# A change to a kernel

A Trainium2 kernel in raw Bass. Each change is traced through the code before it is run; then its result is given, and at the end why.

## The inputs

The reference program's inputs, by name, type and shape:

~~~text
x: float32 [10000, 512]
src: int32 [20000]
dst: int32 [20000]
L0_gnn_W1: float32 [512, 1024]
L0_gnn_att_src1: float32 [4, 256]
L0_gnn_att_dst1: float32 [4, 256]
L0_gnn_b1: float32 [1024]
L0_gnn_W2: float32 [1024, 1024]
L0_gnn_att_src2: float32 [4, 256]
L0_gnn_att_dst2: float32 [4, 256]
L0_gnn_b2: float32 [1024]
L0_gnn_fcW: float32 [1024, 512]
L0_gnn_fcb: float32 [512]
L0_ffn_gate_w: float32 [1, 512, 8]
L0_ffn_experts: float32 [8, 512, 512]
~~~

## The kernel

This version passes the check below. Parts that the changes do not touch are left out, as marked.

~~~python
from contextlib import ExitStack
import concourse.bass as bass
from concourse import mybir
F32 = mybir.dt.float32
F32R = mybir.dt.float32r
BF16 = mybir.dt.bfloat16
I32 = mybir.dt.int32
ALU = mybir.AluOpType
ACT = mybir.ActivationFunctionType
AX = mybir.AxisListType.X
P = 128
N = 10000
E = 20000
D = 512
HEADS, HID = 4, 256
H = HEADS * HID
KD, KH = D // P, H // P
# ... lines 18 to 20 left out
TT = 84
# ... lines 22 to 25 left out
C0, C1 = 128, 32
SLOPE = 0.2
BIG = 1e30
# ... lines 29 to 32 left out
EPS_LN = 1e-5
# ... lines 34 to 41 left out
    def early(self, lag):
        return isinstance(self.n, int) and self.n < lag
def steps(eng, body, before, after=0, tiles=NT):
# ... lines 45 to 56 left out
def gnn_ffn_kernel(nc, x, src, dst, W1, att_src1, att_dst1, b1, W2, att_src2, att_dst2, b2, fcW, fcb,
                   gate_w, experts, out):
    ctx = ExitStack()
    with ctx:
# ... lines 61 to 68 left out
        xn_rows = dram("xn_rows", (N, D))
        att_rows = [dram(f"att_rows{n}", (NPAD, 2 * HEADS)) for n in (1, 2)]
        ps = [ctx.enter_context(nc.psum_tensor(f"ps{n}", [P, 1024], F32)) for n in range(4)]
        ident = sb("ident", [P, P])
        ones = sb("ones", [P, P])
        before = sb("before", [P, P])
        tile_base = sb("tile_base", [P, TT])
        node_id = sb("node_id", [P, TT])
# ... lines 77 to 91 left out
        early = ExitStack()
# ... lines 93 to 122 left out
        x_in = sbe("x_in", [P, 2, D])
        x_norm = sbe("x_norm", [P, 2, D])
# ... lines 125 to 130 left out
        xT_hi = sbe("xT_hi", [P, 2, D], F32R)
        xT_lo = sbe("xT_lo", [P, 2, D], F32R)
# ... lines 133 to 164 left out
        def sbg(name, shape, dt=F32):
            return gat.enter_context(nc.sbuf_tensor(name, shape, dt))
        ix = sbg("ix", [P, 2, 2, 2], I32)
        dst_row = sbg("dst_row", [P, 2, C0 + C1, 2], I32)
# ... lines 169 to 171 left out
        src_ok = sbg("src_ok", [P, 2, 2, 1], I32)
        near_att = sbg("near_att", [P, 2, 2, 2 * HEADS])
        near_h = [sbg(f"near_h{c}", [P, 2, H]) for c in range(2)]
        diag = [sbg("diag0", [P, HEADS, C0]), sbg("diag1", [P, HEADS, C1])]
        hot_t = sbg("hot_t", [P, 2 * P])
        miss = sbg("miss", [P, C0 + C1])
        seen = sbg("seen", [P, HEADS, C0 + C1])
        hot = sbg("hot", [P, 2, P], F32R)
        hot1 = sbg("hot1", [P, 2, P], F32R)
        top = sbg("top", [P, HEADS])
        m_top = sbg("m_top", [P, HEADS])
        x_maxima = sbg("x_maxima", [P, 2 * HEADS])
        maxima = sbg("maxima", [P, 2 * HEADS])
        e_in = sbg("e_in", [P, 2, HEADS])
        e_own = sbg("e_own", [P, 2, HEADS])
        weight = sbg("weight", [P, 2, HEADS])
        weight_own = sbg("weight_own", [P, 2, HEADS])
        msg_hi = [sbg(f"msg{c}_hi", [P, H], F32R) for c in range(2)]
# ... lines 190 to 195 stand in the diff
        act_lo = sbg("act_lo", [P, H], F32R)
        result = sbg("result", [P, 2, H])
        bias_row = sbg("bias_row", [P, H])
        m_ix = sbg("m_ix", [P, 2], I32)
        m_row = sbg("m_row", [P, P, 2], I32)
        m_small = sbg("m_small", [P, 2])
        m_src = sbg("m_src", [P, 1], I32)
        m_att = sbg("m_att", [P, 2 * HEADS])
        m_diag = sbg("m_diag", [P, HEADS, P])
        m_miss = sbg("m_miss", [P, P])
        x_ix = sbg("x_ix", [P, 2], I32)
        x_row = sbg("x_row", [P, P, 2], I32)
        x_small = sbg("x_small", [P, 3])
        x_src = sbg("x_src", [P, 1], I32)
        x_att = sbg("x_att", [P, 2 * HEADS])
        x_h = sbg("x_h", [P, H])
        x_hot_t = sbg("x_hot_t", [P, P])
# ... lines 213 to 216 left out
        fcb_row = sbg("fcb_row", [P, D])
        x_plus = sbg("x_plus", [P, D])
        ln2 = sbg("ln2", [P, 16])
        xT = sbg("xT", [P, D])
        gate_cols = sbg("gate_cols", [P, KD, EXPERTS])
        half_neg = sbg("half_neg", [P, 1])
        phase = sem("phase")
        small_in = sem("small_in")
        class Layer:
            def __init__(self, n):
                def s(name):
                    return sem(f"{name}_{n}")
                self.listed = [s("listed0"), s("listed1")]
                self.src_ready = s("src_ready")
                self.att_got = [s("att_got0"), s("att_got1")]
                self.h_got = [s("h_got0"), s("h_got1")]
                self.own_got = [s("own_got0"), s("own_got1")]
                self.diag_ready = s("diag_ready")
                self.spread = s("spread")
                self.max_ready = s("max_ready")
                self.at_edges = s("at_edges")
# ... lines 238 to 243 stand in the diff
                self.gathered_ready = s("gathered_ready")
                self.turned = s("turned")
                self.hi_ready = s("hi_ready")
                self.lo_ready = s("lo_ready")
                self.first_done = s("first_done")
                self.second_done = s("second_done")
                self.copied = s("copied")
                self.extra_read = s("extra_read")
                self.stored = [s("stored0"), s("stored1")]
                self.m_listed = s("m_listed")
                self.m_src_ready = s("m_src_ready")
                self.m_got = s("m_got")
                self.m_diag_ready = s("m_diag_ready")
                self.m_spread = s("m_spread")
                self.m_used = s("m_used")
                self.x_listed = s("x_listed")
                self.x_src_ready = s("x_src_ready")
# ... lines 261 to 269 left out
        var_ready = sem("var_ready")
        pow_ready = sem("pow_ready")
        xn2_ready = sem("xn2_ready")
        xn2_turned = sem("xn2_turned")
# ... lines 274 to 281 left out
        ew_hi = sbr("ew_hi", [P, EXPERTS, KD, D], F32R)
        ew_lo = sbr("ew_lo", [P, EXPERTS, KD, D], F32R)
        ew_in = sbr("ew_in", [P, 2, KD, D])
# ... lines 285 to 328 left out
        tT_hi = sbr("tT_hi", [P, 2, D], F32R)
        tT_lo = sbr("tT_lo", [P, 2, D], F32R)
# ... lines 331 to 350 left out
        passed = sem("passed")
# ... lines 352 to 355 left out
        def more_chunks(eng, t, body):
            count = eng.value_load(table[0:1, 1, bass.ds(t.n, 1)], min_val=0, max_val=E // P + 1)
            with eng.If(count > 0):
                before_it = eng.value_load(table[0:1, 2, bass.ds(t.n, 1)], min_val=0, max_val=E // P + 1)
# ... lines 360 to 362 left out
        def _(sp):
# ... lines 364 to 367 left out
            for n, (w, layer, piece) in enumerate(W_PIECES):
# ... lines 369 to 372 left out
                if piece == 0:
                    if layer == 1:
                        sp.wait_ge(w_lo_done, 2)
                    for m, a in enumerate(((att_src1, att_dst1), (att_src2, att_dst2))[layer]):
                        sp.dma_start(att_vec[:, m, :], a.rearrange("(o h) c -> o (h c)", o=1).to_broadcast((P, H))).then_inc(att_in[layer], 16)
            def store_h1(t):
# ... lines 379 to 382 left out
                sp.dma_start(h_rows[0][bass.ds(t.n * P, P), :], h_out[:, t.s, :]).then_inc(h1_stored[t.s], 16)
            def load_x(t):
# ... lines 385 to 389 left out
                sp.dma_start(x_in[0:rows, t.s, :], x[bass.ds(t.n * P, rows), :]).then_inc(x_got[t.s], 16)
# ... lines 391 to 398 left out
            sp.sem_inc(phase, 1)
# ... lines 400 to 406 left out
            sp.dma_start(fcb_row[:], fcb.rearrange("(o n) -> o n", o=1).to_broadcast((P, D))).then_inc(small_in, 16)
            sp.dma_start(gate_cols[:], gate_w[0].rearrange("(k p) e -> p k e", p=P)).then_inc(small_in, 16)
            sp.wait_ge(w_lo_done, len(W_PIECES) + 4)
            def gat_layer(n, L):
                sp.dma_start(bias_row[:], (b1, b2)[n].rearrange("(o n) -> o n", o=1).to_broadcast((P, H))).then_inc(bias_in, 16)
                def lists(t):
                    if t is None:
                        return
                    first = sp.value_load(table[0:1, 0, bass.ds(t.n, 1)], min_val=0, max_val=E)
                    if not t.early(2):
                        sp.wait_ge(L.max_ready, t.n - 1)
                    rows = packed[bass.ds(first, 2 * P), :]
                    sp.dma_start(ix[:, t.s, :, :], rows.rearrange("(c p) w -> p c w", p=P)).then_inc(L.listed[t.s], 16)
                    sp.dma_start(dst_row[:, t.s, :, :].rearrange("p e w -> p (e w)"),
                                 packed[bass.ds(first, C0 + C1), :].rearrange("(o e) w -> o (e w)", o=1).to_broadcast((P, 2 * (C0 + C1)))).then_inc(L.listed[t.s], 16)
                def own_rows(t):
                    if t is None:
                        return
                    if not t.early(2):
                        sp.wait_ge(L.gathered_ready, t.n - 1)
                    sp.dma_start(own[:, t.s, :], h_rows[n][bass.ds(t.n * P, P), :]).then_inc(L.own_got[t.s], 16)
                def x_rows(t):
# ... lines 429 to 435 left out
                    sp.dma_start(x_plus[0:rows, :], x[bass.ds(t.n * P, rows), :]).then_inc(x_again_got, 16)
                def more_lists(t, to, listed, used):
                    if t is None:
                        return
                    def body(v, j):
                        first = sp.value_load(table[0:1, 0, bass.ds(t.n, 1)], min_val=0, max_val=E)
                        start = nc.s_assert_within(first + j * P + (C0 + C1), 0, E + P, skip_runtime_bounds_check_because="a tile's chunks end at most a chunk past the last edge")
                        rows = packed[bass.ds(start, P), :]
                        sp.wait_ge(used, v + 1)
                        sp.dma_start(to[0][:], rows).then_inc(listed, 16)
                        sp.dma_start(to[1][:].rearrange("p e w -> p (e w)"),
                                     rows.rearrange("(o e) w -> o (e w)", o=1).to_broadcast((P, 2 * P))).then_inc(listed, 16)
                    more_chunks(sp, t, body)
                def store(t):
                    if t is None:
                        return
                    if n == 0:
                        sp.wait_ge(L.copied, 2 * (t.n + 1))
                        sp.dma_start(h_rows[1][bass.ds(t.n * P, P), :], result[:, t.s, :]).then_inc(L.stored[t.s], 16)
                    else:
                        sp.wait_ge(xn2_ready, t.n + 1)
                        rows = P if not (isinstance(t.n, int) and t.n == NT - 1) else LAST
                        sp.dma_start(out[bass.ds(t.n * P, rows), :], result[0:rows, t.s, 0:D]).then_inc(L.stored[t.s], 16)
                        sp.dma_start(xn_rows[bass.ds(t.n * P, rows), :], result[0:rows, t.s, D:2 * D]).then_inc(L.stored[t.s], 16)
# ... lines 460 to 473 left out
                sp.sem_inc(phase, 1)
# ... lines 475 to 484 left out
        def _(pool):
# ... lines 486 to 492 left out
            pool.memset(eps_col[:], EPS_LN)
            pool.iota(iota[:], pattern=[[1, P]], base=0, channel_multiplier=0, allow_small_or_imprecise_dtypes=True)
            pool.iota(tile_base[:], pattern=[[P, TT]], base=0, channel_multiplier=0, allow_small_or_imprecise_dtypes=True)
            pool.iota(node_id[:], pattern=[[P, TT]], base=0, channel_multiplier=1, allow_small_or_imprecise_dtypes=True)
            pool.drain()
            pool.affine_select(out=ident[:], in_=ident[:], compare_op=ALU.not_equal, fill=1.0, base=0,
# ... lines 499 to 509 left out
            def scatter(k, c, wait):
                slot = c % 4
                if wait is not None:
                    pool.wait_ge(scattered[slot], wait)
                    pool.sem_inc(passed, 1)
                pool.tensor_copy(pos_col[:, slot, :], e_pos[:, bass.ds(2 * k + c, 1)]).then_inc(col_copied, 1)
                pool.tensor_copy(row_col[:, slot, :], e_row[:, bass.ds(2 * k + c, 1), :].rearrange("p o w -> p (o w)")).then_inc(col_copied, 1)
                pool.wait_ge(col_copied, 2 * (2 * k + c) + 2)
                pool.sem_inc(passed, 1)
# ... lines 519 to 533 left out
            pool.memset(near_att[:], 0.0)
            pool.memset(hot_t[:], 0.0)
# ... lines 536 to 542 left out
            def gat_layer(n, L):
# ... lines 544 to 547 left out
                def spread_diag(to, terms, rows):
                    one = ident[0:rows, 0:to.shape[2]].rearrange("p (o e) -> p o e", o=1).to_broadcast((rows, HEADS, to.shape[2]))
                    return pool.tensor_tensor(to[0:rows, :, :], one, terms.rearrange("p (h o) -> p h o", o=1).to_broadcast((rows, HEADS, to.shape[2])), ALU.mult)
                def gathers(t):
                    if t is None:
                        return
                    if not t.early(2):
                        pool.wait_ge(L.msg_ready, t.n - 1)
                        pool.sem_inc(passed, 1)
                    pool.wait_ge(L.src_ready, t.n + 1)
                    pool.sem_inc(passed, 1)
                    fetch(near_att[:, t.s, 0, :], att_rows[n], src_ok[:, t.s, 0, :], L.att_got[t.s])
                    fetch(near_att[0:C1, t.s, 1, :], att_rows[n], src_ok[0:C1, t.s, 1, :], L.att_got[t.s])
                    fetch(near_h[0][:, t.s, :], h_rows[n], src_ok[:, t.s, 0, :], L.h_got[t.s])
                    fetch(near_h[1][0:C1, t.s, :], h_rows[n], src_ok[0:C1, t.s, 1, :], L.h_got[t.s])
                def diagonals(t):
                    if t is None:
                        return
                    pool.wait_ge(L.att_got[t.s], 32 * (t.h + 1))
                    if not t.early(1):
                        pool.wait_ge(L.spread, t.n)
                    pool.sem_inc(passed, 1)
                    spread_diag(diag[0], near_att[:, t.s, 0, 0:HEADS], C0)
                    spread_diag(diag[1], near_att[0:C1, t.s, 1, 0:HEADS], C1)
                    pool.sem_inc(passed, 1)
                    pool.engine_nop().then_inc(L.diag_ready, 1)
                def own_messages(t):
# ... lines 575 to 586 stand in the diff
                    fetch(m_att[:], att_rows[n], m_src[:], L.m_got)
                    pool.wait_ge(L.m_got, 16 * (v + 1))
                    pool.sem_inc(passed, 1)
                    spread_diag(m_diag, m_att[:, 0:HEADS], P).then_inc(L.m_diag_ready, 1)
                def x_body(v, j):
                    pool.wait_ge(L.x_src_ready, v + 1)
                    pool.sem_inc(passed, 1)
                    fetch(x_att[:], att_rows[n], x_src[:], L.x_got)
                    fetch(x_h[:], h_rows[n], x_src[:], L.x_got)
                def plus(t):
                    if t is None or n == 0:
                        return
                    pool.wait_ge(x_again_got, 16 * (t.n + 1))
                    if t.early(1):
                        pool.wait_ge(small_in, 32)
                    pool.sem_inc(passed, 1)
                    pool.tensor_tensor(x_plus[:], x_plus[:], fcb_row[:], ALU.add).then_inc(x_plus_ready, 1)
                def power(t):
                    if t is None or n == 0:
                        return
                    pool.wait_ge(var_ready, t.n + 1)
# ... lines 608 to 621 stand in the diff
                pool.wait_ge(phase, 10 + 5 * n)
            gat_layer(0, layers[0])
            gat_layer(1, layers[1])
            pool.memset(ones_b[:], 1.0)
            pool.memset(zeros_r[:], 0.0)
            pool.memset(zero_rb[:], 0.0)
            pool.memset(bit[:], 1 << (FLOAT_BITS - 1))
            pool.memset(found[:], 0)
            pool.tensor_copy(before_b[:], before[:])
            pool.iota(expert_of[:], pattern=[[1, EXPERTS], [0, BLOCKS]], base=0, channel_multiplier=0)
            pool.tensor_scalar(outside[:], node_id[:, 0:NT], float(N), None, ALU.is_ge)
            pool.tensor_scalar(inside[:], node_id[:, NT - 1:NT], float(N), None, ALU.is_lt)
            pool.tensor_scalar(outside_neg[:], node_id[:, NT - 1:NT], float(N), -BIG, ALU.is_ge, ALU.mult)
            pool.tensor_scalar(past_end[:], node_id[:, 0:1], float(LAST_ROWS), None, ALU.is_ge)
            pool.tensor_scalar(tile_no[:], tile_base[:, 0:NT], 1.0 / P, None, ALU.mult)
            pool.drain().then_inc(consts, 1)
            for e in range(EXPERTS):
                pool.wait_ge(ew_hi_done, e + 1)
                pool.tensor_tensor(ew_lo[:, e, :, :], ew_in[:, e % 2, :, :], ew_hi[:, e, :, :].bitcast(F32), ALU.subtract).then_inc(ew_lo_done, 1)
            tokens_end = pool.to_reg(N - 1)
            pool.wait_ge(ew_lo_done, EXPERTS)
            def fetch(t):
                if t is None:
                    return
                if not t.early(2):
                    pool.wait_ge(tok_turned, t.n - 1)
                    pool.sem_inc(passed, 1)
                pool.wait_ge(fetch_ready, t.n + 1)
                pool.sem_inc(passed, 1)
# ... lines 651 to 653 left out
            def add(t):
# ... lines 655 to 660 left out
                pool.sem_inc(passed, 1)
# ... lines 662 to 669 left out
        def _(act):
# ... lines 671 to 704 left out
            def gat_layer(n, L):
                def by_head(to, rows, h, w):
                    for m in range(HEADS):
                        act.activation(to[0:rows, m * HID:(m + 1) * HID], h[0:rows, m * HID:(m + 1) * HID], ACT.Copy, scale=w[0:rows, m:m + 1])
# ... lines 709 to 721 left out
                def copy_out(t, half):
# ... lines 723 to 727 left out
                    act.activation(result[:, t.s, half * 512:half * 512 + 512], ps[0][:, half * 512:half * 512 + 512], ACT.Copy).then_inc(L.copied, 1)
                def messages(t):
                    if t is None:
                        return
                    act.wait_ge(L.e_ready, t.n + 1)
# ... lines 733 to 735 left out
                    act.activation(weight_own[:, t.s, :], e_own[:, t.s, :], ACT.Exp)
                    for c in range(2):
                        act.activation(weight[:, c, :], e_in[:, c, :], ACT.Exp, bias=drop[:, t.s, c:c + 1])
                    act.drain()
                    act.activation(weight_own[:, t.s, :], weight_own[:, t.s, :], ACT.Copy, scale=self_count[:, bass.ds(t.n, 1)])
                    by_head(msg_hi[0], C0, near_h[0][:, t.s, :], weight[:, 0, :])
                    act.drain().then_inc(L.weighed, 1)
                    by_head(msg_hi[1], C1, near_h[1][:, t.s, :], weight[:, 1, :])
                    act.drain().then_inc(L.weighed, 1)
# ... lines 745 to 792 left out
            def scale(t):
# ... lines 794 to 801 left out
                act.activation(y_tok[:, t.s, :], ps[2 * t.s][:, 0:512], ACT.Copy, scale=factor[:, bass.ds(t.n, 1), :].rearrange("p o w -> p (o w)")).then_inc(y_ready, 1)
# ... lines 803 to 807 left out
        def _(pe):
# ... lines 809 to 868 left out
            def gat_layer(n, L):
                w_hi, w_lo = ((wB_hi, wB_lo), (wA_hi, wA_lo))[n]
                width = (H, D)[n]
                pe.sem_inc(L.x_used, 1)
                def turn(t):
                    if t is None:
                        return
                    pe.wait_ge(L.gathered_ready, t.n + 1)
                    if not t.early(1):
                        pe.wait_ge(L.lo_ready, t.n)
                    for k in range(KH):
                        mm = pe.transpose(ps[1][:, k * P:(k + 1) * P], gathered[:, k * P:(k + 1) * P], ident[:])
                    mm.then_inc(L.turned, 1)
                def sums(t, after):
# ... lines 883 to 890 left out
                    add(C0, hot[:, t.s, :], (msg_hi[0], msg_lo[0]), True, False)
                    if after is not None:
                        pe.wait_ge(L.e_ready, after.n + 1)
# ... lines 894 to 904 left out
                    add(C1, hot1[0:C1, t.s, :], (msg_hi[1], msg_lo[1]), False, True)
                    pe.matmul(by_node, hot1[0:C1, t.s, :].bitcast(F32), weight[0:C1, 1, :], start=False, stop=True).then_inc(L.summed, 1)
                def spread(t):
# ... lines 908 to 912 left out
                    elif not t.early(1):
                        pe.wait_ge(L.e_ready, 1)
# ... lines 915 to 918 left out
                    pe.matmul(ps[3][:, 640:640 + HEADS * C1], ones[0:C1, :], diag[1][0:C1, :, :].rearrange("p h e -> p (h e)"),
# ... lines 920 to 924 left out
                def at_edges(t):
# ... lines 926 to 928 left out
                    for c in range(2):
                        mm = pe.matmul(ps[3][:, 520 + 8 * c:528 + 8 * c], hot_t[:, c * P:(c + 1) * P], maxima[:], start=True, stop=True)
                    mm.then_inc(L.at_edges, 1)
# ... lines 932 to 954 left out
                def gate_turn(t):
# ... lines 956 to 960 left out
                    for k in range(KD):
                        mm = pe.transpose(ps[0][:, 512 + k * P:512 + (k + 1) * P], result[:, t.s, D + k * P:D + (k + 1) * P], ident[:])
# ... lines 963 to 973 left out
                def step(s):
# ... lines 975 to 977 left out
                    at_edges(s(2))
# ... lines 979 to 1031 left out
            def product(t):
                if t is None:
                    return
                expert = pe.value_load(expert_of[0:1, bass.ds(t.n, 1)], min_val=0, max_val=EXPERTS - 1)
# ... lines 1036 to 1039 left out
                for k in range(KD):
                    a = slice(k * P, (k + 1) * P)
                    hi, lo = (w[:, bass.ds(expert, 1), k, :].rearrange("p o n -> p (o n)") for w in (ew_hi, ew_lo))
# ... lines 1043 to 1051 left out
        def _(dve):
            dve.wait_ge(edges_in, 64)
            dve.wait_ge(consts, 1)
            dve.tensor_tensor(e_other[:], e_src[:], e_dst[:], ALU.not_equal)
# ... lines 1056 to 1067 left out
            dve.tensor_tensor(e_count[:], e_count[:], e_other[:], ALU.subtract)
# ... lines 1069 to 1074 left out
            for n, (w, layer, piece) in enumerate(W_PIECES):
# ... lines 1076 to 1079 left out
                for m in range(2):
                    row = att_vec[:, m, :].rearrange("p (o n) -> p o n", o=1).to_broadcast((P, 2, H))
# ... lines 1082 to 1088 left out
                dve.tensor_tensor(wa_lo[layer][:, 2 * piece:2 * piece + 2, :], wa_f[:, 2 * piece:2 * piece + 2, :],
                                  wa_hi[layer][:, 2 * piece:2 * piece + 2, :].bitcast(F32), ALU.subtract)
                dve.wait_ge(w_hi_done, n + 1)
                dve.tensor_tensor(lo[:, cols], stage[:, n % 2, :], hi[:, cols].bitcast(F32), ALU.subtract)
                dve.drain().then_inc(w_lo_done, 1)
            def statistics(t):
# ... lines 1095 to 1097 left out
                dve.bn_stats(ln_stats[:, t.s, :], x_in[:, t.s, :])
                dve.drain()
                dve.bn_aggr(ln_mv[:, t.s, :], ln_stats[:, t.s, :]).then_inc(mv_ready, 1)
            def one_hots(t):
# ... lines 1102 to 1105 left out
                for u in range(2):
                    j, slot = bass.ds(2 * t.n + u, 1), 2 * t.s + u
# ... lines 1108 to 1111 left out
            def normalise(t):
# ... lines 1113 to 1115 left out
                dve.reciprocal(ln_rstd[:, t.s, :], ln_std[:, t.s, :])
                dve.drain()
                dve.scalar_tensor_tensor(ln_step[:, t.s, :], ln_mv[:, t.s, 1:2], EPS_LN, ln_rstd[:, t.s, :], ALU.add, ALU.mult)
# ... lines 1119 to 1127 left out
                dve.tensor_scalar(x_norm[:, t.s, :], x_in[:, t.s, :], ln_mv[:, t.s, 0:1], ln_rstd[:, t.s, 0:1],
                                  ALU.subtract, ALU.mult).then_inc(xn_ready, 1)
            def low(t):
# ... lines 1131 to 1133 left out
                dve.tensor_tensor(xT_lo[:, t.s, :], ps[1][:, t.s * 512:t.s * 512 + 512], xT_hi[:, t.s, :].bitcast(F32),
                                  ALU.subtract).then_inc(xlo_ready, 1)
            def right(t):
# ... lines 1137 to 1142 left out
                dve.tensor_reduce(att[0][:, bass.ds(t.n, 1), :].rearrange("p o a -> p (o a)"), ps[3][:, 512:528].rearrange("p (v a) -> p a v", v=2), AX, ALU.add)
# ... lines 1144 to 1159 left out
            dve.tensor_scalar(loops_i[:], tile_sum[0:1, :], float(P - 1 - C0 - C1), 0.0, ALU.add, ALU.max)
            dve.drain()
            dve.tensor_tensor(table[:, 0, :], tile_scan[0:1, :], tile_sum[0:1, :], ALU.subtract)
# ... lines 1163 to 1168 left out
            dve.tensor_tensor(table[:, 2, :], loops_scan[:], loops_f[:], ALU.subtract)
            dve.drain().then_inc(table_done, 1)
            dve.drain().then_inc(phase, 1)
            dve.wait_ge(phase, 5)
            for n in range(4):
                dve.wait_ge(w_hi_done, len(W_PIECES) + n + 1)
                dve.tensor_tensor(wA_lo[:, n * 1024:(n + 1) * 1024], own[:, n % 2, :], wA_hi[:, n * 1024:(n + 1) * 1024].bitcast(F32), ALU.subtract).then_inc(w_lo_done, 1)
            dve.wait_ge(small_in, 32)
            dve.wait_ge(consts, 2)
            def gat_layer(n, L):
                dve.sem_inc(L.m_used, 1)
                dve.wait_ge(bias_in, 16 * (n + 1))
                def low(t):
                    if t is None:
                        return
                    dve.wait_ge(L.hi_ready, t.n + 1)
                    dve.scalar_tensor_tensor(act_lo[:], ps[1][:], 0.0, act_hi[:].bitcast(F32), ALU.max, ALU.subtract).then_inc(L.lo_ready, 1)
                def leaky(to, a):
# ... lines 1187 to 1192 stand in the diff
                    dve.drain()
                    dve.tensor_scalar(off_tile[:, t.s, :], at_tile[:, t.s, :], float(P), float(NOWHERE), ALU.is_ge, ALU.mult)
                    dve.tensor_scalar(drop[:, t.s, :], at_tile[:, t.s, :], float(P), -BIG, ALU.is_ge, ALU.mult)
                    dve.drain()
                    dve.tensor_tensor(src_ok[:, t.s, :, :].rearrange("p c o -> p (c o)"), ix[:, t.s, :, 0], off_tile[:, t.s, :], ALU.add).then_inc(L.src_ready, 1)
                def keep_maxima(t):
                    if t is None:
                        return
                    dve.tensor_copy(x_maxima[:], maxima[:])
                def masks(t):
                    if t is None:
                        return
# ... lines 1205 to 1225 stand in the diff
                        dve.tensor_scalar(m_small[:, 0:1], m_ix[:].bitcast(F32)[:, 1:2], tile_base[:, bass.ds(t.n, 1)], None, ALU.subtract)
                        dve.tensor_scalar(m_miss[:], m_row[:].bitcast(F32)[:, :, 1], node_id[:, bass.ds(t.n, 1)], None, ALU.is_equal)
                        dve.drain()
                        dve.tensor_scalar(m_small[:, 1:2], m_small[:, 0:1], float(P), float(NOWHERE), ALU.is_ge, ALU.mult)
                        dve.tensor_scalar(m_miss[:], m_miss[:], 1.0, BIG, ALU.subtract, ALU.mult)
                        dve.drain()
                        dve.tensor_tensor(m_src[:], m_ix[:, 0:1], m_small[:, 1:2], ALU.add).then_inc(L.m_src_ready, 1)
                        dve.wait_ge(L.m_spread, v + 1)
                        dve.tensor_tensor(seen[:, :, 0:P], ps[3][:, 0:512].rearrange("p (h e) -> p h e", h=HEADS),
                                          m_miss[:].rearrange("p (o e) -> p o e", o=1).to_broadcast((P, HEADS, P)), ALU.add)
                        dve.drain()
                        dve.tensor_reduce(m_top[:], seen[:, :, 0:P], AX, ALU.max)
                        dve.drain()
                        dve.tensor_tensor(top[:], top[:], m_top[:], ALU.max)
                        dve.drain().then_inc(L.m_used, 1)
                    more_chunks(dve, t, m_body)
                    dve.tensor_tensor(e_own[:, t.s, :], mine[:, 0:HEADS], mine[:, HEADS:2 * HEADS], ALU.add)
                    dve.tensor_tensor(top[:], top[:], mine[:, HEADS:2 * HEADS], ALU.add)
                    dve.tensor_copy(maxima[:, HEADS:2 * HEADS], mine[:, HEADS:2 * HEADS])
                    dve.drain()
                    leaky(maxima[:, 0:HEADS], top[:])
                    leaky(e_own[:, t.s, :], e_own[:, t.s, :])
# ... lines 1248 to 1263 stand in the diff
                    for c, rows in ((0, C0), (1, C1)):
                        dve.wait_ge(L.weighed, 2 * t.n + 1 + c)
                        for m in range(HEADS):
                            cols = slice(m * HID, (m + 1) * HID)
                            dve.scalar_tensor_tensor(msg_lo[c][0:rows, cols], near_h[c][0:rows, t.s, cols], weight[0:rows, c, m:m + 1],
                                                     msg_hi[c][0:rows, cols].bitcast(F32), ALU.mult, ALU.subtract)
                    dve.drain().then_inc(L.msg_ready, 1)
                def x_body_of(t):
                    def x_body(v, j):
                        dve.wait_ge(L.x_listed, 32 * (v + 1))
                        dve.tensor_scalar(x_small[:, 0:1], x_ix[:].bitcast(F32)[:, 1:2], tile_base[:, bass.ds(t.n, 1)], None, ALU.subtract)
                        dve.tensor_scalar(x_hot_t[:], x_row[:].bitcast(F32)[:, :, 1], node_id[:, bass.ds(t.n, 1)], None, ALU.is_equal)
                        dve.drain()
                        dve.tensor_scalar(x_hot[:], iota[:], x_small[:, 0:1], None, ALU.is_equal)
                        dve.tensor_scalar(x_small[:, 1:2], x_small[:, 0:1], float(P), float(NOWHERE), ALU.is_ge, ALU.mult)
                        dve.tensor_scalar(x_small[:, 2:3], x_small[:, 0:1], float(P), -BIG, ALU.is_ge, ALU.mult)
                        dve.drain()
                        dve.tensor_tensor(x_src[:], x_ix[:, 0:1], x_small[:, 1:2], ALU.add)
                        dve.drain().then_inc(L.x_src_ready, 1)
                        dve.wait_ge(L.x_at_edges, v + 1)
                        dve.wait_ge(L.x_got, 32 * (v + 1))
                        dve.tensor_tensor(x_e[:], x_att[:, 0:HEADS], ps[3][:, HEADS:2 * HEADS], ALU.add)
                        dve.drain()
                        leaky(x_e[:], x_e[:])
                        dve.drain()
                        dve.tensor_tensor(x_e[:], x_e[:], ps[3][:, 0:HEADS], ALU.subtract).then_inc(L.x_e_ready, 1)
                    return x_body
                def denominators(t):
                    if t is None:
# ... lines 1293 to 1311 stand in the diff
                        return
                    dve.wait_ge(L.second_done, t.n + 1)
                    dve.tensor_reduce(att[1][:, bass.ds(t.n, 1), :].rearrange("p o a -> p (o a)"), ps[3][:, 536:552].rearrange("p (v a) -> p a v", v=2), AX, ALU.add).then_inc(L.extra_read, 1)
                def gate_terms(t):
                    if t is None or n == 0:
                        return
                    dve.wait_ge(gates_done, t.n + 1)
                    dve.tensor_copy(gates[:, bass.ds(t.n, 1), :].rearrange("p o a -> p (o a)"), ps[3][:, 544:552]).then_inc(L.extra_read, 1)
                def residual(t):
                    if t is None or n == 0:
                        return
                    dve.wait_ge(L.second_done, t.n + 1)
                    dve.wait_ge(x_plus_ready, t.n + 1)
                    if not t.early(2):
# ... lines 1326 to 1353 stand in the diff
                    residual(s(-1))
# ... lines 1355 to 1370 stand in the diff
                dve.wait_ge(phase, 10 + 5 * n)
            gat_layer(0, layers[0])
            gat_layer(1, layers[1])
            dve.wait_ge(consts, 3)
            dve.tensor_scalar(work[:], gates[:], GATE_MIN, None, ALU.max)
            dve.drain().then_inc(to_log, 1)
            dve.wait_ge(from_log, 1)
            def by_token(a):
                return a.rearrange("p (t o) -> p t o", o=1).to_broadcast((P, NT, EXPERTS))
            def by_expert(a):
                return a.rearrange("p (o e) -> p o e", o=1).to_broadcast((P, NT, EXPERTS))
            def mask_outside():
                dve.drain()
                dve.tensor_scalar(logp[:, NT - 1, :], logp[:, NT - 1, :], outside_neg[:, 0:1], None, ALU.add)
                dve.drain()
            mask_outside()
            for i in range(SINKHORN_ITERS):
# ... lines 1388 to 1395 left out
                dve.tensor_tensor(work[:], logp[:], by_expert(col_a[:]), ALU.subtract).then_inc(to_log, 1)
# ... lines 1397 to 1401 left out
                dve.tensor_tensor(logp[:], logp[:], by_expert(col_a[:]), ALU.subtract)
# ... lines 1403 to 1405 left out
                dve.tensor_tensor(work[:], logp[:], by_token(row_a[:]), ALU.subtract).then_inc(to_log, 1)
# ... lines 1407 to 1411 left out
                dve.tensor_tensor(logp[:], logp[:], by_token(row_a[:]), ALU.subtract)
# ... lines 1413 to 1416 left out
            dve.tensor_scalar(prob[:, NT - 1, :], prob[:, NT - 1, :], inside[:, 0:1], outside[:, NT - 1:NT], ALU.mult, ALU.subtract)
# ... lines 1418 to 1436 left out
            def ranks(within, whole):
# ... lines 1438 to 1442 left out
                dve.tensor_tensor(work[:], scan[:], work[:], ALU.subtract)
# ... lines 1444 to 1478 left out
            def hots(t):
# ... lines 1480 to 1483 left out
                lo = place_lo[:, bass.ds(t.n, 1), :].rearrange("p o e -> p (e o)")
                hi = place_hi[:, bass.ds(t.n, 1), :].rearrange("p o e -> p (e o)")
                val = code[:, bass.ds(t.n, 1), :].rearrange("p o e -> p (e o)")
                def wide(a, n):
                    return a.rearrange("p (e o) -> p e o", o=1).to_broadcast((P, EXPERTS, n))
                dve.tensor_tensor(place_hot[:, t.s, :, :], iota[:].rearrange("p (o n) -> p o n", o=1).to_broadcast((P, EXPERTS, P)), wide(lo, P), ALU.is_equal)
                dve.tensor_tensor(block_hot[:, t.s, :, :], iota[:, 0:BLOCKS].rearrange("p (o n) -> p o n", o=1).to_broadcast((P, EXPERTS, BLOCKS)), wide(hi, BLOCKS), ALU.is_equal)
                dve.drain()
                dve.tensor_scalar(block_val[:, t.s, :, 0, :], block_hot[:, t.s, :, :], tile_no[:, bass.ds(t.n, 1)], None, ALU.mult)
                dve.tensor_scalar(block_val[:, t.s, :, 1, :], block_hot[:, t.s, :, :], node_id[:, 0:1], None, ALU.mult)
# ... lines 1494 to 1505 left out
            dve.reciprocal(scan[:, 0:BLOCKS, :].rearrange("p b e -> p e b"), place[:, 0:BLOCKS, :].rearrange("p b e -> p e b"))
# ... lines 1507 to 1511 left out
            def fetch_index(t):
# ... lines 1513 to 1516 left out
                dve.tensor_copy(fetch_at[:, t.s, :], token[:, bass.ds(t.n, 1), :].rearrange("p o w -> p (o w)")).then_inc(fetch_ready, 1)
            def add_index(t):
# ... lines 1519 to 1522 left out
                dve.tensor_copy(add_at[:, t.s, :], token[:, bass.ds(t.n, 1), :].rearrange("p o w -> p (o w)")).then_inc(add_ready, 1)
            def low(t):
# ... lines 1525 to 1527 left out
                dve.tensor_tensor(tT_lo[:, t.s, :], ps[1][:, t.s * 512:t.s * 512 + 512], tT_hi[:, t.s, :].bitcast(F32), ALU.subtract).then_inc(tok_lo, 1)
# ... lines 1529 to 1535 left out
_OUTS = [((N, D), 'float32')]
# ... lines 1537 to 1554 left out
~~~

## The check

Each version is built for the chip and then run in the instruction-level simulator with its race detector on. The run must end, and the outputs must be finite and agree with the reference within bounds. A version can fail by a data race, a semaphore race, a deadlock, NaN or inf, wrong values, a read of memory that it has not written, or a refusal by the build. The simulator fills memory that was never written with NaN and refuses most reads of bytes that still belong to an earlier tile.

## Change 1, to the kernel above

~~~diff
--- before.py
+++ after.py
@@ -190,6 +190,7 @@
         msg_lo = [sbg(f"msg{c}_lo", [P, H], F32R) for c in range(2)]
         own = sbg("own", [P, 2, H])
         own_msg = sbg("own_msg", [P, H])
+        own_weight = sbg("own_weight", [P, HEADS])
         denom = sbg("denom", [P, HEADS])
         gathered = sbg("gathered", [P, H])
         act_hi = sbg("act_hi", [P, H], F32R)
@@ -238,6 +239,7 @@
                 self.e_ready = s("e_ready")
                 self.weighed = s("weighed")
                 self.msg_ready = s("msg_ready")
+                self.own_weighed = s("own_weighed")
                 self.own_ready = s("own_ready")
                 self.summed = s("summed")
                 self.denom_read = s("denom_read")
@@ -575,12 +577,13 @@
                     if t is None:
                         return
                     pool.wait_ge(L.own_got[t.s], 16 * (t.h + 1))
-                    pool.wait_ge(L.weighed, 2 * t.n + 1)
-                    if not t.early(1):
-                        pool.wait_ge(L.gathered_ready, t.n)
+                    pool.wait_ge(L.own_weighed, t.n + 1)
                     pool.sem_inc(passed, 1)
                     pool.tensor_tensor(own_msg[:].rearrange("p (h c) -> p h c", h=HEADS), own[:, t.s, :].rearrange("p (h c) -> p h c", h=HEADS),
-                                       weight_own[:, t.s, :].rearrange("p (h o) -> p h o", o=1).to_broadcast((P, HEADS, HID)), ALU.mult).then_inc(L.own_ready, 1)
+                                       own_weight[:].rearrange("p (h o) -> p h o", o=1).to_broadcast((P, HEADS, HID)), ALU.mult).then_inc(L.own_ready, 1)
+                    pool.wait_ge(L.own_ready, 2 * t.n + 1)
+                    pool.sem_inc(passed, 1)
+                    pool.tensor_tensor(own_msg[:], own_msg[:], bias_row[:], ALU.add).then_inc(L.own_ready, 1)
                 def m_body(v, j):
                     pool.wait_ge(L.m_src_ready, v + 1)
                     pool.sem_inc(passed, 1)
@@ -608,14 +611,14 @@
                     pool.sem_inc(passed, 1)
                     pool.tensor_tensor(ln2[:, 9:10], ln2[:, 8:9], half_neg[:], ALU.pow).then_inc(pow_ready, 1)
                 def step(s):
-                    own_messages(s(1))
-                    power(s(-1))
+                    gathers(s(3))
                     if s(2) is not None:
                         more_chunks(pool, s(2), m_body)
+                    power(s(-1))
                     if s(1) is not None:
                         more_chunks(pool, s(1), x_body)
-                    gathers(s(3))
                     plus(s(0))
+                    own_messages(s(1))
                     diagonals(s(3))
                 steps(pool, step, 3, 1)
                 pool.drain().then_inc(phase, 1)
@@ -1187,6 +1190,7 @@
                     dve.scalar_tensor_tensor(to, a, SLOPE, a, ALU.mult, ALU.max)
                 def sources(t):
                     if t is None:
+                        dve.drain()
                         return
                     dve.wait_ge(L.listed[t.s], 32 * (t.h + 1))
                     dve.tensor_scalar(at_tile[:, t.s, :], ix[:, t.s, :, :].bitcast(F32)[:, :, 1], tile_base[:, bass.ds(t.n, 1)], None, ALU.subtract)
@@ -1205,21 +1209,35 @@
                     dve.tensor_scalar(hot[:, t.s, :], iota[:], at_tile[:, t.s, 0:1], None, ALU.is_equal)
                     dve.tensor_scalar(hot1[0:C1, t.s, :], iota[0:C1, :], at_tile[0:C1, t.s, 1:2], None, ALU.is_equal)
                     dve.tensor_scalar(hot_t[:, 0:C0 + C1], dst_row[:, t.s, :, :].bitcast(F32)[:, :, 1], node_id[:, bass.ds(t.n, 1)], None, ALU.is_equal)
+                    dve.tensor_scalar(miss[:], dst_row[:, t.s, :, :].bitcast(F32)[:, :, 1], node_id[:, bass.ds(t.n, 1)], -BIG, ALU.not_equal, ALU.mult)
                     dve.drain()
-                    dve.tensor_scalar(miss[:], hot_t[:, 0:C0 + C1], 1.0, BIG, ALU.subtract, ALU.mult)
-                    dve.drain()
-                def highest(t):
-                    if t is None:
+                def highest(t, r):
+                    if n == 0:
+                        r = None
+                    if t is None:
+                        if r is not None:
+                            dve.drain()
+                            dve.bn_stats(ln2[:, 0:6], result[:, r.s, 0:D])
+                            dve.drain()
+                            dve.bn_aggr(ln2[:, 6:8], ln2[:, 0:6])
+                            dve.drain()
+                            dve.tensor_scalar(ln2[:, 8:9], ln2[:, 7:8], EPS_LN, None, ALU.add).then_inc(var_ready, 1)
                         return
                     dve.wait_ge(L.spread, t.n + 1)
                     for a, b, bank in ((0, C0, ps[3][:, 0:512]), (C0, C0 + C1, ps[3][:, 640:640 + HEADS * C1])):
                         dve.tensor_tensor(seen[:, :, a:b], bank.rearrange("p (h e) -> p h e", h=HEADS),
                                           miss[:, a:b].rearrange("p (o e) -> p o e", o=1).to_broadcast((P, HEADS, b - a)), ALU.add)
+                    if r is not None:
+                        dve.bn_stats(ln2[:, 0:6], result[:, r.s, 0:D])
                     dve.drain()
                     dve.tensor_reduce(top[:], seen[:], AX, ALU.max)
+                    if r is not None:
+                        dve.bn_aggr(ln2[:, 6:8], ln2[:, 0:6])
                     dve.drain()
                     mine = att[n][:, bass.ds(t.n, 1), :].rearrange("p o a -> p (o a)")
                     dve.tensor_tensor(top[:], top[:], mine[:, 0:HEADS], ALU.max)
+                    if r is not None:
+                        dve.tensor_scalar(ln2[:, 8:9], ln2[:, 7:8], EPS_LN, None, ALU.add).then_inc(var_ready, 1)
                     dve.drain()
                     def m_body(v, j):
                         dve.wait_ge(L.m_listed, 32 * (v + 1))
@@ -1248,16 +1266,6 @@
                     dve.drain()
                     dve.tensor_tensor(e_own[:, t.s, :], e_own[:, t.s, :], maxima[:, 0:HEADS], ALU.subtract)
                     dve.drain().then_inc(L.max_ready, 1)
-                def exponents(t):
-                    if t is None:
-                        return
-                    dve.wait_ge(L.at_edges, t.n + 1)
-                    at = ps[3][:, 520:536].rearrange("p (c a) -> p c a", c=2)
-                    dve.tensor_tensor(e_in[:], near_att[:, t.s, :, 0:HEADS], at[:, :, HEADS:2 * HEADS], ALU.add)
-                    dve.drain()
-                    leaky(e_in[:], e_in[:])
-                    dve.drain()
-                    dve.tensor_tensor(e_in[:], e_in[:], at[:, :, 0:HEADS], ALU.subtract).then_inc(L.e_ready, 1)
                 def low_messages(t):
                     if t is None:
                         return
@@ -1293,19 +1301,19 @@
                         return
                     dve.wait_ge(L.summed, t.n + 1)
                     dve.scalar_tensor_tensor(denom[:], ps[3][:, 512:512 + HEADS], 1e-16, weight_own[:, t.s, :], ALU.add, ALU.add).then_inc(L.denom_read, 1)
+                    dve.drain()
+                    dve.reciprocal(denom[:], denom[:])
+                    dve.drain()
+                    dve.tensor_tensor(own_weight[:], weight_own[:, t.s, :], denom[:], ALU.mult).then_inc(L.own_weighed, 1)
                 def gather(t):
                     if t is None:
                         return
-                    dve.drain()
-                    dve.wait_ge(L.own_ready, t.n + 1)
-                    dve.reciprocal(denom[:], denom[:])
-                    dve.tensor_tensor(own_msg[:], ps[2][:], own_msg[:], ALU.add)
-                    dve.drain()
+                    dve.wait_ge(L.own_ready, 2 * t.n + 2)
                     if not t.early(1):
                         dve.wait_ge(L.turned, t.n)
                     for m in range(HEADS):
                         c = slice(m * HID, (m + 1) * HID)
-                        dve.scalar_tensor_tensor(gathered[:, c], own_msg[:, c], denom[:, m:m + 1], bias_row[:, c], ALU.mult, ALU.add)
+                        dve.scalar_tensor_tensor(gathered[:, c], ps[2][:, c], denom[:, m:m + 1], own_msg[:, c], ALU.mult, ALU.add)
                     dve.drain().then_inc(L.gathered_ready, 1)
                 def terms(t):
                     if t is None or n == 1:
@@ -1326,28 +1334,32 @@
                         dve.wait_ge(L.stored[t.s], 32 * t.h)
                         dve.wait_ge(xn2_turned, t.n - 1)
                     dve.tensor_tensor(result[:, t.s, 0:D], ps[0][:, 0:D], x_plus[:], ALU.add).then_inc(L.copied, 1)
-                def moments(t):
-                    if t is None or n == 0:
-                        return
+                def exponents(t, r):
+                    if n == 0:
+                        r = None
+                    if r is not None:
+                        dve.wait_ge(pow_ready, r.n + 1)
+                    if t is not None:
+                        dve.wait_ge(L.at_edges, t.n + 1)
+                        at = ps[3][:, 520:536].rearrange("p (c a) -> p c a", c=2)
+                        dve.tensor_tensor(e_in[:], near_att[:, t.s, :, 0:HEADS], at[:, :, HEADS:2 * HEADS], ALU.add)
+                    if r is not None:
+                        dve.tensor_tensor(ln2[:, 10:11], ln2[:, 9:10], ln2[:, 9:10], ALU.mult)
                     dve.drain()
-                    dve.bn_stats(ln2[:, 0:6], result[:, t.s, 0:D])
+                    if t is not None:
+                        leaky(e_in[:], e_in[:])
+                    if r is not None:
+                        dve.tensor_tensor(ln2[:, 10:11], ln2[:, 10:11], ln2[:, 8:9], ALU.mult)
                     dve.drain()
-                    dve.bn_aggr(ln2[:, 6:8], ln2[:, 0:6])
-                    dve.drain()
-                    dve.tensor_scalar(ln2[:, 8:9], ln2[:, 7:8], EPS_LN, None, ALU.add).then_inc(var_ready, 1)
-                def normalise2(t):
-                    if t is None or n == 0:
-                        return
-                    dve.wait_ge(pow_ready, t.n + 1)
-                    dve.tensor_tensor(ln2[:, 10:11], ln2[:, 9:10], ln2[:, 9:10], ALU.mult)
-                    dve.drain()
-                    dve.tensor_tensor(ln2[:, 10:11], ln2[:, 10:11], ln2[:, 8:9], ALU.mult)
-                    dve.drain()
+                    if t is not None:
+                        dve.tensor_tensor(e_in[:], e_in[:], at[:, :, 0:HEADS], ALU.subtract).then_inc(L.e_ready, 1)
+                    if r is None:
+                        return
                     dve.tensor_scalar(ln2[:, 10:11], ln2[:, 10:11], -0.5, 1.5, ALU.mult, ALU.add)
                     dve.drain()
                     dve.tensor_tensor(ln2[:, 11:12], ln2[:, 9:10], ln2[:, 10:11], ALU.mult)
                     dve.drain()
-                    dve.tensor_scalar(result[:, t.s, D:2 * D], result[:, t.s, 0:D], ln2[:, 6:7], ln2[:, 11:12], ALU.subtract, ALU.mult)
+                    dve.tensor_scalar(result[:, r.s, D:2 * D], result[:, r.s, 0:D], ln2[:, 6:7], ln2[:, 11:12], ALU.subtract, ALU.mult)
                     dve.drain().then_inc(xn2_ready, 1)
                 def step(s):
                     terms(s(-1))
@@ -1355,16 +1367,14 @@
                     keep_maxima(s(1))
                     sources(s(3))
                     low(s(0))
-                    highest(s(2))
-                    moments(s(-1))
-                    exponents(s(2))
+                    highest(s(2), s(-1))
+                    exponents(s(2), s(-1))
                     if s(1) is not None:
                         more_chunks(dve, s(1), x_body_of(s(1)))
-                    normalise2(s(-1))
                     denominators(s(1))
-                    gather(s(1))
                     masks(s(3))
                     low_messages(s(2))
+                    gather(s(1))
                     gate_terms(s(-2))
                 steps(dve, step, 3, 3)
                 dve.drain().then_inc(phase, 1)
~~~

### Trace

1. The diff in order.
 - `own_weight` [P, HEADS] is new, and `own_weighed` is a new semaphore per layer.
 - Pool `own_messages` waits on `own_weighed`, multiplies by `own_weight`, waits on its own first increment, and adds `bias_row`. `own_ready` now rises by 2 per tile. The waits on `weighed` and `gathered_ready` are gone.
 - Pool step order becomes gathers, m chunks, power, x chunks, plus, own_messages, diagonals.
 - `sources(None)` drains. `miss` comes straight from `dst_row`.
 - The old `moments` merges into `highest(t, r)` and `normalise2` into `exponents(t, r)`.
 - `denominators` also computes the reciprocal and `own_weight`.
 - `gather` reads `ps[2]` directly, and runs after masks and low_messages.

2. Space and names. `own_weight` adds 16 bytes per partition, and two semaphores are added. The first write of `own_weight` is in `denominators(t)`, and its reader waits `own_weighed >= t.n + 1`. It is never read unwritten.

3. Counts of `own_ready`. Tile 0: the multiply gives 1, Pool waits 1, the add gives 2, and `gather` waits `2 * 0 + 2`. Tile 1: 3, then 4. Tile 78: 157, then 158. Pool alone increments, and the wait for `2t+1` also orders the in-place add after the multiply across the Q7 cores. Could a left-out line wait on `own_ready` with the old count? Act lines 733 to 735 might, guarding `weight_own`. Such a wait would pass earlier and cannot block. The slot is still guarded: Act `messages(t)` waits `e_ready >= t+1`, and `exponents(t)` follows `denominators(t-2)` on the Vector queue with drains between.

4. Reuse of `own_weight`, `own_msg` and `denom`, each with one slot. For tile 5, `denominators(5)` writes `denom` and `own_weight` one step after `gather(4)`, which waited for `own_ready` 10 and ends in `dve.drain()`. Pool has therefore finished reading `own_weight` of tile 4. Pool writes `own_msg` of tile 5 only after `own_weighed` 6, raised after that drain. This replaces the removed wait on `gathered_ready`. The `weighed` wait protected Pool's read of `weight_own`, which Pool no longer makes; Vector reads it after `summed`, as its first denominator operation already did.

5. `denominators` as a chain: add, drain, in-place reciprocal, drain, multiply. The Trainium skill's VectorE page warns that its automatic flush does not make a same-engine read after write safe; each dependent pair here has an explicit drain. `gather` reads `denom` later still.

6. `bias_row` is now read by Pool. Pool has no printed wait on `bias_in`, but Vector waits `bias_in` at `16 * (n + 1)` before any `own_weighed`, so the load is ordered through it. For layer 1, all layer 0 adds precede Pool's `drain().then_inc(phase, 1)`. SP's wait after its own phase increment is in left-out lines.

7. `gather` and `ps[2]`. Formerly `msg_ready` of tile k+1 came after `gather(k)`, and still does: in step k-1 the order is `low_messages(s(2))`, tile k+1, then `gather(s(1))`, tile k. That needs correcting: the new order puts `low_messages(k+1)` before `gather(k)`, so `msg_ready` k+2 no longer implies that `ps[2]` has been read. Can `sums(k+1)` overwrite it? Lines 883 to 890 are out. `sums(t, after)` waits `e_ready` of `after`, so the same PE queue must have issued `at_edges(after)` earlier. The step calls `at_edges(s(2))`, which reads `maxima` of tile k+2. Those come from `highest(k+2)` in Vector step k, after `gather(k)` of step k-1. If `sums(s(1), s(2))` is the call, as the shared bank of `ps[3]` suggests, PE is ordered behind the read. `turn(k)` also waits `gathered_ready` k+1 and feeds `low(s(0))`, which precedes `highest`. The exact call is left out, but the printed dependencies close it on that reading.

8. `gather` operands: `ps[2][:, c]` is one PSUM tensor input, `own_msg` is SBUF, the scalar is `[P, 1]`. Each 256-column slice stays in one bank. Algebra: `ps*inv + (own*w*inv + bias)` equals the old `(ps+own*w)*inv + bias` up to rounding.

9. `miss`: equal gives 0 times -BIG, which is -0; unequal gives -1e30. The old form gave 0 and -1e30. `highest` reads it a step later, after the drain. `lists(t+2)` waits `max_ready >= t+1`, which follows `masks(t)`, so `dst_row` holds.

10. `highest` with r. Does `bn_stats` see `result` from `residual`? If `s(3)` exists, `sources` has drains; if not, the new `dve.drain()` runs. Then `bn_stats`, drain, `bn_aggr`, drain, `tensor_scalar` of `ln2[:, 8:9]`. In the tail with t None the same chain is explicit. One `var_ready` per tile in either branch. For n == 0, r is None throughout.

11. `exponents`: `at` is set whenever t exists. Column 10 of `ln2` is squared, drained, multiplied, drained, then read. At layer 1's first step r is None and there is no `pow_ready` wait; in the tail t is None and only the r part runs. Column 6:8 is next rewritten a step later, after the final drain.

12. Deadlock over Pool order in step k. `gathers(k+3)` needs `msg_ready` k+2, that is low_messages of k+1 in Vector step k-1, and `src_ready`, issued before `highest`. The m chunks match `highest`'s body. `var_ready` is raised before that body, and `pow_ready` is waited after it, so m chunks then power is acyclic. The x chunks match the body after `exponents`. `own_messages(k+1)` waits for `denominators`, reached after `sums`. `gather(k+1)` then waits for Pool. `low_messages(k+2)` needs only Act's `messages`, which needs `e_ready`.

13. Does `plus(k)` now standing before `own_messages` close a cycle? It waits for SP's `x_rows(k)`. `own_rows(t)` waits `gathered_ready >= t-1`: as `own_rows(s(2))` that is tile k, done in step k-1. Only a farther prefetch placed ahead of `x_rows` would cycle; the SP step is left out. Likewise Act must take tile k+1's turned rows after `messages(k+2)`, consistent with `low(s(0))` on Vector.

14. Weighing. No printed line gives a fault. The riskiest new access is `gather` reading `ps[2]` after `low_messages`, closed by `max_ready` and `at_edges(s(2))` standing ahead of the next sums while `s(2)` exists, and by `turn`'s wait on `gathered_ready`. The remaining risk is the unseen SP, Act and PE step orders. The forecast is a pass.

Verdict before the run: it passes the check (chance of passing: 82 in 100).

### Result

The version passed the check.

## Why change 1 passed

A near version failed with a data race:

~~~text
RaceCondition: Single-core race (core 0)
READ(result) without proper synchronization with prior op WRITE(result) which is DVE instruction #8205, but this READ is only synchronized with DVE instructions through #8204.
Prior Instruction I-17335 : DVE TensorTensor wait:S[xn2_turned]>=74 out=[dt.float32@result_set+1024:[[2048, 128], [1, 512]]] in=[dt.float32@ps0_set:[[1024, 128], [1, 512]], dt.float32@x_plus_set:[[512, 128], [1, 512]]] op=AluOpType.add  update:S[copied_2]++1
Current Instruction I-17342 : DVE BNStats out=[dt.float32@ln2_set:[[16, 128], [1, 6]]] in=[dt.float32@result_set+1024:[[2048, 128], [1, 512]]] 
~~~

From that version to this one:

~~~diff
--- before.py
+++ after.py
@@ -1191,4 +1191,5 @@
                 def sources(t):
                     if t is None:
+                        dve.drain()
                         return
                     dve.wait_ge(L.listed[t.s], 32 * (t.h + 1))
~~~

The change removes `moments`, whose first instruction after its guard was `dve.drain()`, and starts `dve.bn_stats(ln2[:, 0:6], result[:, r.s, 0:D])` inside `highest(s(2), s(-1))`. When tile t exists, that branch has no drain between `residual(s(-1))` and `bn_stats`. While `s(3)` exists, the drains inside `sources` stand between them. Once `s(2)` is also None, `highest` drains first itself.

One step lies between. N = 10000 and P = 128 give 79 tiles, so in step 76 of layer 1 `s(3)` is None, `s(2)` is 78 and `s(-1)` is 75. Only the new `dve.drain()` in `sources` separates write and read there.

The near version differs by that line alone. Its message names exactly this pair: the `TensorTensor` waits `xn2_turned` >= 74, which is `t.n - 1` for tile 75, and writes `result_set+1024`, slot 1. The `BNStats` reads the same bytes, synchronized only through #8204 while the write is #8205.

The rule comes from the message, and the VectorE skill page agrees that the automatic flush does not make a same-engine read after write safe. That page also measured one intervening Vector operation removing the staleness. `keep_maxima`, `low` and two additions stand between here, so harm on a chip from the near version is not run and uncertain.

The trace in hindsight. The forecast was right. Step 10 decided it: with no `s(3)`, "the new `dve.drain()` runs", though it gave no tile numbers and the last step named `ps[2]` as the riskiest access instead. Step 7 says "and still does"; the new order puts `low_messages(k+1)` before `gather(k)`, as the same step then corrects. Step 11 says "Column 10 of `ln2` is squared"; column 9 is squared into column 10. Steps 7 and 13 rested on left-out PE, SP and Act lines, and step 6 partly on an unseen SP wait. The pass settles those doubts for the simulator only.

To carry over. When a block that began with a drain is merged into another on the same Vector queue, check each None combination of a software pipeline's tail, above all the step where one stage has ended and the next still runs, for a drain between writer and reader.
